# A change to a kernel

A Trainium2 kernel in raw Bass. Each change is traced through the code before it is run; then its result is given, and at the end why.

## The inputs

The reference program's inputs, by name, type and shape:

~~~text
x: float32 [4, 512, 256]
ctx_1024: float32 [4, 64, 256]
L0_attn_query_proj: float32 [16, 16, 256]
L0_attn_key_proj: float32 [16, 16, 256]
L0_attn_value_proj: float32 [16, 64, 256]
L0_attn_output_proj: float32 [256, 16, 64]
L0_xattn_fm_w: float32 [16, 16]
L0_xattn_fm_b: float32 [16]
L0_xattn_fc_w: float32 [256, 512]
L0_xattn_fc_b: float32 [256]
L0_ffn_W_r: float32 [256, 256]
L0_ffn_W_k: float32 [256, 256]
L0_ffn_W_v: float32 [256, 256]
L0_ffn_mu_r: float32 [256]
L0_ffn_mu_k: float32 [256]
~~~

## The kernel

This version passes the check below. Parts that the changes do not touch are left out, as marked.

~~~python
from contextlib import ExitStack
import concourse.bass as bass
from concourse import mybir
F32 = mybir.dt.float32
F32R = mybir.dt.float32r
ALU = mybir.AluOpType
ACT = mybir.ActivationFunctionType
AX_X = mybir.AxisListType.X
P = 128
B, N, D = 4, 512, 256
H, KD, VD = 16, 16, 64
L, FE = 64, 32
EPS = 1e-5
DC = D // P
NT = N // P
NP = H // 2
# ... lines 17 to 27 stand in the diff
    (3, "qk", 0, (1, 1)), (4, "qk_lo", 0, (1, 1)),
# ... lines 29 to 46 stand in the diff
    (41, "fr", -1, (0,)), (42, "fk", -1, (0,)),
# ... lines 48 to 53 stand in the diff
FIRST = [
    ("ln1", 0, (0,)), ("ln1", 0, (1,)), ("cut", 0, ("qk",)),
    ("t1", 0, (0,)), ("t1_lo", 0, (0,)), ("t1", 0, (1,)), ("t1_lo", 0, (1,)),
    ("qk", 0, (0, 0)), ("qk_lo", 0, (0, 0)), ("qk", 0, (0, 1)), ("qk_lo", 0, (0, 1)),
# ... lines 58 to 64 stand in the diff
    for r in range(B + 1):
        for step in range(STEPS):
            stages = [(name, r + off, args) for at, name, off, args in sorted(PLAN, key=lambda e: e[0])
                      if at == step and 0 <= r + off < B]
            rounds.append((r * STEPS + step, stages))
    return rounds
def bank_uses(steps):
    uses, n = {}, 0
    for _, stages in steps:
        for unit in stages:
# ... lines 75 to 78 left out
def build(nc, x, ctx_t, wqk, wv, wo, fm_t, fm_b, wfc, fc_b, wffn, mu, ident, sign, out):
    steps = schedule()
    uses = bank_uses(steps)
    with ExitStack() as ctx:
        def sb(name, shape, dt=F32):
# ... lines 84 to 96 stand in the diff
        id_sb = sb("id_sb", [P, P])
        sign_sb = sb("sign_sb", [P, 1])
        power = sb("power", [P, 2])
        xn = [sb("xn1", [P, 2, D]), sb("xn23", [P, 2, D])]
        stats = [sb("stats1", [P, 2, 6]), sb("stats23", [P, 2, 6])]
        mv = [sb("mv1", [P, 2, 2]), sb("mv23", [P, 2, 2])]
        nmean = [sb("nmean1", [P, 2]), sb("nmean23", [P, 2])]
# ... lines 104 to 110 stand in the diff
        nmax = sb("nmax", [P, E_RING])
        esum = sb("esum", [P, 2 * E_RING])
        rsum = sb("rsum", [P, 4, 2])
        ot_hi, ot_lo = sb("ot_hi", [P, 4, N], F32R), sb("ot_lo", [P, 4, N], F32R)
# ... lines 115 to 149 stand in the diff
        dve_chain, pool_chain = sem("dve_chain"), sem("pool_chain")
        xt_hi_ready, qk_hi_ready = sem("xt_hi_ready"), sem("qk_hi_ready")
        scores_ready, nmax_ready, exp_ready = sem("scores_ready"), sem("nmax_ready"), sem("exp_ready")
# ... lines 153 to 158 stand in the diff
        block = ctx.enter_context(nc.Block())
        def bank(unit):
            return m_bank[uses[unit][0]]
# ... lines 162 to 164 left out
        def wait_emptied(eng, unit):
            i, before = uses[unit]
            eng.wait_ge(emptied[i], before + 1)
        def wait_bank(eng, unit):
# ... lines 169 to 174 stand in the diff
            high = (g - OE_LAG) // 8 if g >= OE_LAG and (g - OE_LAG) % 8 == 0 else None
            keep = lambda n, top: n if n is not None and n < top else None
            return keep(scale, TILES // 2), keep(weigh, TILES // 2), keep(high, B * NP)
        @block.sync
        def _(sp):
            xv = x.rearrange("(t p) d -> p t d", p=P)
            sp.dma_start(x_sb[:, 0:NT, :], xv[:, 0:NT, :]).then_inc(x_in[0], 16)
# ... lines 182 to 189 stand in the diff
                for s in range(2):
                    sp.dma_start(fm_sb[h * KD:(h + 1) * KD, h // 4, h % 4, s, :], fm_t).then_inc(fm_in, 16)
# ... lines 192 to 200 stand in the diff
                if b:
                    for i in range(STACK):
# ... lines 203 to 209 stand in the diff
                    sp.wait_ge(stack_out[o][p // 4], 64 * (b + 1))
                    if n >= STACK and o == 0:
                        sp.wait_ge(scores_ready, 8 * (n - STACK + 1))
                    rows = stacked[o, p // 4].rearrange("h k i n -> (h k i) n")
                    at = (p % 4) * P
# ... lines 215 to 229 stand in the diff
                pe.matmul(dst, a_hi, b_hi, start=first, stop=False)
                pe.matmul(dst, a_lo, b_hi, start=False, stop=False)
                return pe.matmul(dst, a_hi, b_lo, start=False, stop=last)
            def scores(g):
                n, j = g // 8, g % 8
                m, par = j // 2, j % 2
# ... lines 236 to 238 left out
                if g >= S_BANKS:
                    pe.wait_ge(exp_ready, g - S_BANKS + 1)
                rows = slice(64 * par, 64 * par + 64)
                pe.matmul(s_bank[g % S_BANKS][:, :], k_st[rows, n % STACK, m * P:(m + 1) * P],
# ... lines 243 to 253 stand in the diff
                def t(b, half):
                    unit = (f"t{k}", b, (half,))
# ... lines 256 to 261 left out
                    for c in range(DC):
                        for t2 in range(2):
                            mm = pe.transpose(bank(unit)[:, c * HALF + t2 * P:c * HALF + (t2 + 1) * P],
# ... lines 265 to 279 left out
            def v(b, hh, m):
# ... lines 281 to 285 left out
                for d in range(DC):
                    mm = matmul3(bank(unit)[:, :], xt_hi[:, d, m * P:(m + 1) * P], xt_lo[:, d, m * P:(m + 1) * P],
                                 wv_hi[:, d, hh * 512:(hh + 1) * 512], wv_lo[:, d, hh * 512:(hh + 1) * 512],
                                 d == 0, d == DC - 1)
                mm.then_inc(filled[uses[unit][0]], 1)
            def op(b, hh, tt):
                unit = ("op", b, (hh, tt))
# ... lines 293 to 299 stand in the diff
                        mm = matmul3(bank(unit)[:, t2 * D:(t2 + 1) * D], ot_hi[:, p, at:at + P], ot_lo[:, p, at:at + P],
                                     wo_hi[:, 4 * hh + p, :], wo_lo[:, 4 * hh + p, :], p == 0, p == 3)
                mm.then_inc(filled[uses[unit][0]], 1)
            def kf_(b, gg):
                unit = ("kf", b, (gg,))
                wait_bank(pe, unit)
                pe.wait_ge(fm_ready, 1)
                pe.wait_ge(ctx_in, 16)
                for i in range(2):
                    mm = pe.matmul(bank(unit)[:, i * HALF:(i + 1) * HALF],
# ... lines 310 to 312 left out
            def kv(b):
                unit = ("kv", b, ())
                wait_bank(pe, unit)
                for gg in range(2):
                    wait_emptied(pe, ("kf", 0, (gg,)))
                for i in range(4):
                    mm = pe.transpose(bank(unit)[:, i * P:(i + 1) * P], kf[:, i, b].rearrange("p r l -> p (r l)"),
                                      id_sb[:, :])
                mm.then_inc(filled[uses[unit][0]], 1)
            def z(b, half, gg):
# ... lines 323 to 332 stand in the diff
                wait_bank(pe, unit)
                wait_emptied(pe, ("z", b, (t // 2, gg)))
                if t == 0:
                    pe.wait_ge(kblk_ready, b + 1)
                for i in range(2):
                    mm = pe.matmul(bank(unit)[:, i * HALF:(i + 1) * HALF],
                                   qf[:, 2 * gg + i, (t % 2) * P:(t % 2 + 1) * P],
                                   kblk[:, 2 * gg + i].rearrange("p h l -> p (h l)"), start=True, stop=True)
                mm.then_inc(filled[uses[unit][0]], 1)
            def pt(b, t, gg):
                unit = ("pt", b, (t, gg))
                wait_bank(pe, unit)
# ... lines 345 to 351 stand in the diff
                wait_bank(pe, unit)
                for t in (2 * half, 2 * half + 1):
                    wait_emptied(pe, ("pt", b, (t, gg)))
                wait_emptied(pe, ("kv", b, ()))
                for i in range(2):
                    for q in range(2):
                        pair = 4 * gg + 2 * i + q
                        mm = pe.matmul(bank(unit)[64 * q:64 * q + 64, i * HALF:(i + 1) * HALF], vblk[:, pair, :],
                                       pt_sb[:, pair, :], start=True, stop=True)
                mm.then_inc(filled[uses[unit][0]], 1)
            def fc(b, half):
                unit = ("fc", b, (half,))
                wait_bank(pe, unit)
# ... lines 365 to 375 stand in the diff
                wait_bank(pe, unit)
                pe.wait_ge(mix_ready, 2 * b + half + 1)
                for t2 in range(2):
                    for c in range(DC):
                        mm = pe.matmul(bank(unit)[:, t2 * D:(t2 + 1) * D], mix_r[:, c, t2 * P:(t2 + 1) * P],
                                       wffn_sb[:, 0, c, :], start=(c == 0), stop=(c == DC - 1))
                mm.then_inc(filled[uses[unit][0]], 1)
# ... lines 383 to 413 left out
        def _(act):
# ... lines 415 to 421 left out
            def ot_high(n):
                act.wait_ge(av_done, NT * (n + 1))
# ... lines 424 to 430 stand in the diff
                    act.activation(wqk_hi[:, :, 0:D], wqk_raw[:, :, 0:D], ACT.Copy, scale=KD ** -0.5)
                    act.activation(wqk_hi[:, :, D:], wqk_raw[:, :, D:], ACT.Copy).then_inc(wgt_hi, 1)
# ... lines 433 to 441 stand in the diff
                if b:
                    wait_filled(act, ("v", b - 1, (1, NT - 1)))
                    wait_filled(act, ("qk", b - 1, (1, 1)))
                act.activation(xt_hi[:, :, half * HALF:(half + 1) * HALF],
                               bank(unit)[:, :].rearrange("p (c n) -> p c n", c=DC), ACT.Copy).then_inc(xt_hi_ready, 1)
# ... lines 447 to 460 stand in the diff
                                   bank(unit)[:, :].rearrange("p (h v) -> p h v", h=8), ACT.Copy)\
                       .then_inc(emptied[uses[unit][0]], 1)
            def kf_(b, gg):
                unit = ("kf", b, (gg,))
                wait_filled(act, unit)
                for twice in range(2):
                    for i in range(2):
                        ins = act.activation(kf[:, 2 * gg + i, :, twice, :],
                                             bank(unit)[:, i * HALF:(i + 1) * HALF].rearrange("p (b l) -> p b l", b=B),
                                             ACT.Exp, bias=fmb[:, 0:1])
                ins.then_inc(emptied[uses[unit][0]], 1)
            def t2(b, half):
                unit = ("t2", b, (half,))
                wait_filled(act, unit)
# ... lines 475 to 482 stand in the diff
                if (b, half) != (0, 0):
                    pb, ph = (b, 0) if half else (b - 1, 1)
                    wait_filled(act, ("xs", pb, (2 * ph + 1, gg)))
                act.activation(qf[:, 2 * gg:2 * gg + 2, :], bank(unit)[:, :].rearrange("p (g n) -> p g n", g=2),
                               ACT.Exp, bias=fmb[:, 0:1]).then_inc(emptied[uses[unit][0]], 1)
# ... lines 488 to 494 stand in the diff
                if (b, t) >= (0, 2):
                    pb, ph = (b, 0) if t >= 2 else (b - 1, 1)
                    wait_filled(act, ("pv", pb, (ph, gg)))
                act.activation(pt_sb[:, 4 * gg:4 * gg + 4, (t % 2) * P:(t % 2 + 1) * P],
                               bank(unit)[:, :].rearrange("p (i n) -> p i n", i=4), ACT.Copy)\
                   .then_inc(emptied[uses[unit][0]], 1)
            def pv(b, half, gg):
                unit = ("pv", b, (half, gg))
                wait_filled(act, unit)
# ... lines 504 to 511 stand in the diff
                if b and half == 0:
                    act.wait_ge(mix_ready, 2 * b)
                act.activation(xt3[:, :, 1 + half * HALF:1 + (half + 1) * HALF],
                               bank(unit)[:, :].rearrange("p (c n) -> p c n", c=DC), ACT.Copy)\
                   .then_inc(emptied[uses[unit][0]], 1)
            def fr(b, half):
# ... lines 518 to 522 left out
                act.activation(gate[:, :, :], bank(unit)[:, :].rearrange("p (t d) -> p t d", t=2), ACT.Tanh,
                               scale=0.5).then_inc(emptied[uses[unit][0]], 1)
            def fk(b, half):
                unit = ("fk", b, (half,))
                wait_filled(act, unit)
                if (b, half) != (0, 0):
                    pb, ph = (b, 0) if half else (b - 1, 1)
# ... lines 530 to 536 stand in the diff
                if n is not None:
# ... lines 538 to 544 left out
        def _(dve):
            chained = [0]
            def link(ins):
                chained[0] += 1
                ins.then_inc(dve_chain, 1)
                dve.wait_ge(dve_chain, chained[0])
# ... lines 551 to 555 left out
            def row_sums(n):
                dve.wait_ge(exp_ready, 2 * n + 2)
                at = (2 * n) % (2 * E_RING)
                if n >= 4:
                    dve.wait_ge(v_scaled, n - 3)
# ... lines 561 to 567 stand in the diff
                    dve.wait_ge(wgt_hi, 1)
                    dve.scalar_tensor_tensor(out=wqk_lo[:, :, 0:D], in0=wqk_raw[:, :, 0:D], scalar=KD ** -0.5,
                                             in1=wqk_hi[:, :, 0:D].bitcast(F32), op0=ALU.mult, op1=ALU.subtract)
                    dve.tensor_tensor(wqk_lo[:, :, D:], wqk_raw[:, :, D:], wqk_hi[:, :, D:].bitcast(F32),
                                      ALU.subtract).then_inc(wgt_lo, 1)
                elif which == "v":
# ... lines 574 to 582 stand in the diff
                    i = k > 1
                    count = 2 * b + half if k == 1 else 4 * b + 2 * (k - 2) + half
                    if k == 1:
                        dve.wait_ge(x_in[b], 16)
                    elif k == 2:
                        wait_emptied(dve, ("op", b, (1, half)))
                    else:
                        wait_emptied(dve, ("fc", b, (half,)))
# ... lines 591 to 597 stand in the diff
                    link(ins)
# ... lines 599 to 601 left out
            def t1_lo(b, half):
                unit = ("t1", b, (half,))
                dve.wait_ge(xt_hi_ready, 2 * b + half + 1)
                at = slice(half * HALF, (half + 1) * HALF)
                dve.tensor_tensor(xt_lo[:, :, at], bank(unit)[:, :].rearrange("p (c n) -> p c n", c=DC),
                                  xt_hi[:, :, at].bitcast(F32), ALU.subtract).then_inc(emptied[uses[unit][0]], 1)
# ... lines 608 to 619 stand in the diff
                                    bank(unit)[:, :].rearrange("p (h v) -> p h v", h=8))\
                       .then_inc(emptied[uses[unit][0]], 1)
# ... lines 622 to 628 stand in the diff
                                  x_sb[:, at:at + 2, :], ALU.add).then_inc(emptied[uses[unit][0]], 1)
            def feat(b):
                dve.wait_ge(fm_in, 16 * 25)
# ... lines 632 to 637 stand in the diff
                if b:
                    wait_filled(dve, ("xs", b - 1, (NT - 1, 0)))
                    wait_filled(dve, ("xs", b - 1, (NT - 1, 1)))
                else:
                    dve.wait_ge(consts_set, 2)
                for h in range(4):
                    ins = dve.tensor_scalar(kblk[32 * h:32 * h + 32, :, h, :], kf[32 * h:32 * h + 32, :, b, 0, :],
# ... lines 645 to 649 left out
                for q in range(2):
                    ins = dve.tensor_copy(vblk[64 * q:64 * q + 64, :, q * FE:(q + 1) * FE],
                                          v4[64 * q:64 * q + 64, :, q, :])
                ins.then_inc(emptied[uses[unit][0]], 1)
            def xs(b, t, gg):
                unit = ("xs", b, (t, gg))
                wait_filled(dve, unit)
# ... lines 657 to 672 stand in the diff
                dve.reciprocal(xrec[:, n % 4, :], xsum[:, n % 4, :]).then_inc(xrec_ready, 1)
            def fc(b, half):
# ... lines 675 to 688 stand in the diff
                    wait_filled(dve, ("fk", pb, (ph,)))
                cur = xt3[:, :, 1 + half * HALF:1 + (half + 1) * HALF]
                prev = xt3[:, :, half * HALF:(half + 1) * HALF]
                link(dve.tensor_tensor(mix_k[:, :, :], cur, prev, ALU.subtract))
                for c in range(DC):
                    ins = dve.scalar_tensor_tensor(out=mix_r[:, c, :], in0=mix_k[:, c, :], scalar=mu_sb[:, 0, c:c + 1],
                                                   in1=prev[:, c, :], op0=ALU.mult, op1=ALU.add)
                link(ins)
                for c in range(DC):
                    ins = dve.scalar_tensor_tensor(out=mix_k[:, c, :], in0=mix_k[:, c, :], scalar=mu_sb[:, 1, c:c + 1],
                                                   in1=prev[:, c, :], op0=ALU.mult, op1=ALU.add)
                ins.then_inc(mix_ready, 1)
            def fv(b, half):
# ... lines 702 to 708 stand in the diff
                wait_emptied(dve, unit)
# ... lines 710 to 715 stand in the diff
                n, _, pair = lagged(g)
# ... lines 717 to 726 left out
        def _(pool):
# ... lines 728 to 740 left out
            def norm_apply(k):
                def ln(b, half):
# ... lines 743 to 747 left out
                    if k == 1 and count:
                        pb, ph = (b, 0) if half else (b - 1, 1)
                        wait_filled(pool, ("t1", pb, (ph,)))
                    elif k > 1 and count:
# ... lines 752 to 765 stand in the diff
                return ln
# ... lines 767 to 773 stand in the diff
                wait_emptied(pool, ("fk", b, (half,)))
                pool.tensor_tensor(kact[:, :, :], kact[:, :, :], kact[:, :, :], ALU.mult).then_inc(kact_ready, 1)
            parts = {"ln1": norm_apply(1), "ln2": norm_apply(2), "ln3": norm_apply(3), "xn": xn_, "fk": fk}
# ... lines 777 to 815 left out
~~~

## The check

Each version is built for the chip and then run in the instruction-level simulator with its race detector on. The run must end, and the outputs must be finite and agree with the reference within bounds. A version can fail by a data race, a semaphore race, a deadlock, NaN or inf, wrong values, a read of memory that it has not written, or a refusal by the build. The simulator fills memory that was never written with NaN and refuses most reads of bytes that still belong to an earlier tile.

## Change 1, to the kernel above

~~~diff
--- before.py
+++ after.py
@@ -17,11 +17,13 @@
 HALF = N // 2
 STEPS = NP * NT * 2
 TILES = B * STEPS
-S_BANKS, MISC_BANKS = 3, 4
+S_BANKS, AV_BANKS, MISC_BANKS = 3, 2, 3
 E_RING = 8
+X_RING = 3
 STACK = 4
 AV_LAG, SCALE_LAG = 6, 2
 OE_LAG = 2 * NT + AV_LAG - 1
+X_TILES = 3
 BANKED = {"t1", "qk", "v", "op", "t2", "kv", "kf", "z", "xs", "pt", "pv", "fc", "t3", "fr", "fk", "fv"}
 PLAN = [
     (1, "qk", 0, (1, 0)), (2, "qk_lo", 0, (1, 0)),
@@ -29,18 +31,18 @@
     (1, "ld", 0, (3,)), (9, "ld", 0, (4,)), (17, "ld", 0, (5,)), (25, "ld", 0, (6,)), (33, "ld", 0, (7,)),
     (8, "op", -1, (1, 0)), (9, "ln2", -1, (0,)), (10, "op", -1, (1, 1)), (12, "ln2", -1, (1,)),
     (6, "kv", -1, ()),
-    (7, "v", 0, (1, 0)), (9, "v", 0, (1, 1)), (12, "t2", -1, (0,)), (16, "t2", -1, (1,)),
+    (7, "v", 0, (1, 0)), (9, "v", 0, (1, 1)), (12, "t2", -1, (0,)), (13, "t2_lo", -1, (0,)), (17, "t2_lo", -1, (1,)), (16, "t2", -1, (1,)),
     (13, "v", 0, (1, 2)), (14, "z", -1, (0, 0)), (15, "z", -1, (0, 1)),
     (17, "v", 0, (1, 3)), (22, "z", -1, (1, 0)), (23, "z", -1, (1, 1)),
     (18, "xs", -1, (0, 0)), (19, "xs", -1, (0, 1)), (20, "xs", -1, (1, 0)), (21, "xs", -1, (1, 1)),
     (20, "xn", -1, (0, 0)), (21, "xn", -1, (0, 1)), (22, "xn", -1, (1, 0)), (23, "xn", -1, (1, 1)),
     (23, "pt", -1, (0, 0)), (24, "pt", -1, (0, 1)), (25, "xs", -1, (2, 0)), (25, "pt", -1, (1, 0)),
     (26, "xs", -1, (2, 1)), (26, "pt", -1, (1, 1)), (27, "xn", -1, (2, 0)), (28, "xn", -1, (2, 1)),
-    (27, "pv", -1, (0, 0)), (28, "pv", -1, (0, 1)),
+    (27, "pv", -1, (0, 0)), (28, "pv", -1, (0, 1)), (28, "pv_lo", -1, (0, 0)), (29, "pv_lo", -1, (0, 1)),
     (28, "xs", -1, (3, 0)), (29, "xs", -1, (3, 1)), (30, "xn", -1, (3, 0)), (31, "xn", -1, (3, 1)),
     (30, "pt", -1, (2, 0)), (31, "pt", -1, (2, 1)), (31, "fc", -1, (0,)), (32, "ln3", -1, (0,)),
     (33, "pt", -1, (3, 0)), (34, "pt", -1, (3, 1)), (35, "t3", -1, (0,)), (36, "mix", -1, (0,)),
-    (35, "pv", -1, (1, 0)), (36, "pv", -1, (1, 1)), (38, "fc", -1, (1,)), (39, "ln3", -1, (1,)),
+    (35, "pv", -1, (1, 0)), (36, "pv", -1, (1, 1)), (36, "pv_lo", -1, (1, 0)), (37, "pv_lo", -1, (1, 1)), (38, "fc", -1, (1,)), (39, "ln3", -1, (1,)),
     (33, "ln1", 1, (0,)), (38, "ln1", 1, (1,)),
     (37, "t1", 1, (0,)), (38, "t1_lo", 1, (0,)), (39, "t1", 1, (1,)), (40, "t1_lo", 1, (1,)),
     (40, "op", 0, (0, 0)), (42, "op", 0, (0, 1)),
@@ -48,6 +50,7 @@
     (43, "t3", -1, (1,)), (44, "mix", -1, (1,)),
     (44, "qk", 1, (0, 0)), (45, "qk_lo", 1, (0, 0)), (46, "qk", 1, (0, 1)), (47, "qk_lo", 1, (0, 1)),
     (48, "fv", -1, (0,)), (50, "fr", -1, (1,)), (51, "fk", -1, (1,)), (57, "fv", -1, (1,)),
+    (60, "x_load", 2, ()),
     (52, "ld", 1, (0,)), (53, "ld", 1, (1,)), (57, "ld", 1, (2,)),
     (52, "v", 1, (0, 0)), (54, "v", 1, (0, 1)), (59, "v", 1, (0, 2)), (61, "v", 1, (0, 3)),
 ]
@@ -58,7 +61,7 @@
     ("ld", 0, (0,)), ("ld", 0, (1,)), ("ld", 0, (2,)),
     ("cut", 0, ("v",)),
     ("v", 0, (0, 0)), ("v", 0, (0, 1)), ("v", 0, (0, 2)), ("v", 0, (0, 3)),
-    ("feat", 0, ()), ("kf", 0, (0,)), ("kf", 0, (1,)), ("cut", 0, ("o",)),
+    ("feat", 0, ()), ("kf", 0, (0,)), ("kf", 0, (1,)), ("cut", 0, ("fc",)), ("cut", 0, ("o",)),
 ]
 def schedule():
     rounds = [(-1, FIRST)]
@@ -84,13 +87,14 @@
             return ctx.enter_context(nc.sbuf_tensor(name, shape, dt))
         def sem(name):
             return ctx.enter_context(nc.semaphore(name))
-        x_sb = sb("x_sb", [P, B * NT, D])
+        x_sb = sb("x_sb", [P, X_RING * NT, D])
         wqk_hi, wqk_lo = sb("wqk_hi", [P, DC, 2 * H * KD], F32R), sb("wqk_lo", [P, DC, 2 * H * KD], F32R)
         wv_hi, wv_lo = sb("wv_hi", [P, DC, H * VD], F32R), sb("wv_lo", [P, DC, H * VD], F32R)
         wo_hi, wo_lo = sb("wo_hi", [P, NP, D], F32R), sb("wo_lo", [P, NP, D], F32R)
-        wfc_sb = sb("wfc_sb", [P, 4, D])
+        wfc_hi, wfc_lo = sb("wfc_hi", [P, 4, D], F32R), sb("wfc_lo", [P, 4, D], F32R)
         wffn_sb = sb("wffn_sb", [P, 3, DC, D])
         fm_sb = sb("fm_sb", [P, 2, 4, 2, KD])
+        fm_hi, fm_lo = sb("fm_hi", [P, 2, P], F32R), sb("fm_lo", [P, 2, P], F32R)
         fmb = sb("fmb", [P, 1])
         fcb = sb("fcb", [P, D])
         mu_sb = sb("mu_sb", [P, 2, DC])
@@ -104,7 +108,7 @@
         veps = [sb("veps1", [P, 2]), sb("veps23", [P, 2])]
         rstd = [sb("rstd1", [P, 2]), sb("rstd23", [P, 2])]
         xt_hi, xt_lo = sb("xt_hi", [P, DC, N], F32R), sb("xt_lo", [P, DC, N], F32R)
-        qkt_hi, qkt_lo = sb("qkt_hi", [P, 2, N], F32R), sb("qkt_lo", [P, 2, N], F32R)
+        qkt_hi, qkt_lo = sb("qkt_hi", [P, N], F32R), sb("qkt_lo", [P, N], F32R)
         q_st, k_st = sb("q_st", [P, STACK, N], F32R), sb("k_st", [P, STACK, N], F32R)
         v_sb = sb("v_sb", [P, NT, H, VD])
         e_sb = sb("e_sb", [P, E_RING, N])
@@ -115,35 +119,38 @@
         kf = sb("kf", [P, 4, B, 2, L])
         kblk = sb("kblk", [P, 4, 4, L])
         vblk = sb("vblk", [P, NP, 2 * FE])
-        xt2 = sb("xt2", [P, DC, HALF])
+        xt2_hi, xt2_lo = sb("xt2_hi", [P, DC, HALF], F32R), sb("xt2_lo", [P, DC, HALF], F32R)
         qf = sb("qf", [P, 4, HALF])
-        sx = sb("sx", [P, 4, 512])
+        sx = sb("sx", [P, X_TILES, 512])
         xmax = sb("xmax", [P, 4, 8])
         xsum = sb("xsum", [P, 4, 8])
         xrec = sb("xrec", [P, 4, 8])
         pt_sb = sb("pt_sb", [P, NP, HALF])
-        oxt = sb("oxt", [P, 4, HALF])
+        oxt_hi, oxt_lo = sb("oxt_hi", [P, 4, HALF], F32R), sb("oxt_lo", [P, 4, HALF], F32R)
         xt3 = sb("xt3", [P, DC, 1 + N])
         mix_r, mix_k = sb("mix_r", [P, DC, HALF]), sb("mix_k", [P, DC, HALF])
         gate = sb("gate", [P, 2, D])
         kact = sb("kact", [P, DC, HALF])
         wqk_raw = qf[:, :, :].rearrange("p g n -> p (g n)").rearrange("p (c n) -> p c n", c=DC)
-        wv_raw = sx[:, :, :].rearrange("p g n -> p (g n)").rearrange("p (c n) -> p c n", c=DC)
-        wo_raw = pt_sb
-        ctx_sb = oxt[:, 0:2, :]
+        wfc_raw = qf
+        wv_raw = pt_sb[:, :, :].rearrange("p g n -> p (g n)").rearrange("p (c n) -> p c n", c=DC)
+        wo_raw = v_sb[:, :, H // 2:, :].rearrange("p t h v -> p t (h v)")
+        as_raw = "p (t i) n -> p t (i n)"
+        ctx_sb = mix_r
         s_bank = [ctx.enter_context(nc.psum_tensor(f"s_bank{i}", [P, 512], F32)) for i in range(S_BANKS)]
-        av_bank = ctx.enter_context(nc.psum_tensor("av_bank", [P, 512], F32))
+        av_bank = [ctx.enter_context(nc.psum_tensor(f"av_bank{i}", [P, 512], F32)) for i in range(AV_BANKS)]
         m_bank = [ctx.enter_context(nc.psum_tensor(f"m_bank{i}", [P, 512], F32)) for i in range(MISC_BANKS)]
         stacked = nc.dram_tensor("stacked", (2, 2, 8, 4, KD, N), F32, kind="Internal").ap()
         x_in = [sem(f"x_in{b}") for b in range(B)]
-        wqk_in, wv_in, wo_in, id_in = sem("wqk_in"), sem("wv_in"), sem("wo_in"), sem("id_in")
+        wqk_in, wv_in, wo_in, wfc_in, id_in = (sem(f"{n}_in") for n in ("wqk", "wv", "wo", "wfc", "id"))
         fm_zero, fm_in, ctx_in, post_in = sem("fm_zero"), sem("fm_in"), sem("ctx_in"), sem("post_in")
         stack_in = [[sem(f"{o}_stack_in{i}") for i in range(STACK)] for o in "qk"]
         stack_out = [[sem(f"{o}_parts_out{c}") for c in range(2)] for o in "qk"]
-        res_out = sem("res_out")
+        res_out = [sem(f"res_out{i}") for i in range(2)]
         filled = [sem(f"filled{i}") for i in range(MISC_BANKS)]
         emptied = [sem(f"emptied{i}") for i in range(MISC_BANKS)]
-        consts_set, wgt_hi, wgt_lo, fm_ready = sem("consts_set"), sem("wgt_hi"), sem("wgt_lo"), sem("fm_ready")
+        consts_set, wgt_hi, wgt_lo, fm_ready, fm_cut = (
+            sem("consts_set"), sem("wgt_hi"), sem("wgt_lo"), sem("fm_ready"), sem("fm_cut"))
         var_ready = [sem("var_ready1"), sem("var_ready23")]
         rstd_ready = [sem("rstd_ready1"), sem("rstd_ready23")]
         xn_ready = [sem("xn_ready1"), sem("xn_ready23")]
@@ -153,6 +160,7 @@
         rsum_ready, v_scaled, av_done = sem("rsum_ready"), sem("v_scaled"), sem("av_done")
         ot_hi_ready, ot_ready = sem("ot_hi_ready"), sem("ot_ready")
         bias_added, kblk_ready = sem("bias_added"), sem("kblk_ready")
+        xt2_hi_ready, oxt_hi_ready = sem("xt2_hi_ready"), sem("oxt_hi_ready")
         xexp_ready, xrec_ready, xp_ready = sem("xexp_ready"), sem("xrec_ready"), sem("xp_ready")
         mix_ready, relu_ready, kact_ready, res_ready = (sem("mix_ready"), sem("relu_ready"),
                                                         sem("kact_ready"), sem("res_ready"))
@@ -169,6 +177,8 @@
             i, before = uses[unit]
             if before:
                 eng.wait_ge(emptied[i], before)
+        def x_at(b, half):
+            return b % X_RING * NT + 2 * half
         def lagged(g):
             scale = (g - SCALE_LAG) // 2 if g >= SCALE_LAG and (g - SCALE_LAG) % 2 == 0 else None
             weigh = (g - AV_LAG) // 2 if g >= AV_LAG and (g - AV_LAG) % 2 == 0 else None
@@ -182,8 +192,8 @@
             sp.dma_start(wqk_raw, wqk).then_inc(wqk_in, 16)
             sp.dma_start(id_sb[:], ident).then_inc(id_in, 16)
             sp.dma_start(wv_raw, wv).then_inc(wv_in, 16)
-            sp.dma_start(wo_raw[:], wo).then_inc(wo_in, 16)
-            sp.dma_start(ctx_sb, ctx_t).then_inc(ctx_in, 16)
+            sp.dma_start(wo_raw, wo.rearrange(as_raw, i=2)).then_inc(wo_in, 16)
+            sp.dma_start(ctx_sb[:], ctx_t).then_inc(ctx_in, 16)
             sp.dma_start(sign_sb[:], sign).then_inc(fm_in, 16)
             sp.wait_ge(fm_zero, 1)
             for h in range(8):
@@ -192,9 +202,10 @@
                 sp.dma_start(fmb[h * KD:(h + 1) * KD, :], fm_b).then_inc(fm_in, 16)
             sp.dma_start(fcb[:], fc_b.partition_broadcast(P)).then_inc(post_in, 16)
             sp.dma_start(mu_sb[:], mu).then_inc(post_in, 16)
-            sp.dma_start(wfc_sb[:], wfc).then_inc(post_in, 16)
+            sp.wait_ge(wgt_lo, 1)
+            sp.dma_start(wfc_raw[:], wfc).then_inc(wfc_in, 16)
             sp.dma_start(wffn_sb[:], wffn).then_inc(post_in, 16)
-            for b in range(1, B):
+            for b in range(1, X_RING):
                 sp.dma_start(x_sb[:, b * NT:(b + 1) * NT, :], xv[:, b * NT:(b + 1) * NT, :]).then_inc(x_in[b], 16)
             def qk_lo(b, c, o):
                 wait_emptied(sp, ("qk", b, (c, o)))
@@ -203,7 +214,7 @@
                         sp.wait_ge(stack_in[o][i], 16 * ((b - 1) * 2 + c + 1))
                 for blk in range(4):
                     part = (qkt_hi, qkt_lo)[blk % 2 if o == 0 else blk // 2]
-                    sp.dma_start(stacked[o, c, :, blk], part[:, o, :].bitcast(F32)).then_inc(stack_out[o][c], 16)
+                    sp.dma_start(stacked[o, c, :, blk], part[:, :].bitcast(F32)).then_inc(stack_out[o][c], 16)
             def ld(b, p):
                 n = b * NP + p
                 for o, st in ((0, q_st), (1, k_st)):
@@ -215,15 +226,22 @@
                     sp.dma_start(st[:, n % STACK, :].bitcast(F32), rows[at:at + P, :]).then_inc(stack_in[o][n % STACK], 16)
             def fv(b, half):
                 sp.wait_ge(res_ready, 2 * b + half + 1)
-                t = b * NT + 2 * half
+                t, at = b * NT + 2 * half, x_at(b, half)
                 sp.dma_start(out.rearrange("(t p) d -> p t d", p=P)[:, t:t + 2, :],
-                             x_sb[:, t:t + 2, :]).then_inc(res_out, 16)
-            parts = {"qk_lo": qk_lo, "ld": ld, "fv": fv}
+                             x_sb[:, at:at + 2, :]).then_inc(res_out[half], 16)
+            def x_load(b):
+                if b >= X_RING:
+                    for half in range(2):
+                        sp.wait_ge(res_out[half], 16 * (b - X_RING + 1))
+                    sp.dma_start(x_sb[:, x_at(b, 0):x_at(b, 0) + NT, :], xv[:, b * NT:(b + 1) * NT, :])\
+                      .then_inc(x_in[b], 16)
+            parts = {"x_load": x_load, "qk_lo": qk_lo, "ld": ld, "fv": fv}
             for g, stages in steps:
                 for name, b, args in stages:
                     if name in parts:
                         parts[name](b, *args)
-            sp.wait_ge(res_out, 16 * 2 * B)
+            for half in range(2):
+                sp.wait_ge(res_out[half], 16 * B)
         @block.tensor
         def _(pe):
             def matmul3(dst, a_hi, a_lo, b_hi, b_lo, first, last):
@@ -243,11 +261,11 @@
                           q_st[rows, n % STACK, :], start=True, stop=True).then_inc(scores_ready, 1)
             def weigh(n):
                 m, p = n % NT, (n // NT) % NP
-                if m == 0 and n:
-                    pe.wait_ge(ot_ready, n // NT)
+                if m == 0 and n // NT >= AV_BANKS:
+                    pe.wait_ge(ot_ready, n // NT - AV_BANKS + 1)
                 pe.wait_ge(v_scaled, n + 1)
                 for par in range(2):
-                    mm = pe.matmul(av_bank[64 * par:64 * par + 64, :], v_sb[:, m, 2 * p + par, :],
+                    mm = pe.matmul(av_bank[n // NT % AV_BANKS][64 * par:64 * par + 64, :], v_sb[:, m, 2 * p + par, :],
                                    e_sb[:, (2 * n + par) % E_RING, :], start=(m == 0), stop=(m == NT - 1))
                 mm.then_inc(av_done, 1)
             def transposed(k):
@@ -293,7 +311,7 @@
                 wait_bank(pe, unit)
                 pe.wait_ge(ot_ready, b * NP + 4 * hh + 4)
                 if b == 0 and hh == 0:
-                    pe.wait_ge(wgt_lo, 3)
+                    pe.wait_ge(wgt_lo, 4)
                 for t2 in range(2):
                     at = (2 * tt + t2) * P
                     for p in range(4):
@@ -323,10 +341,11 @@
                 unit = ("z", b, (half, gg))
                 wait_bank(pe, unit)
                 wait_emptied(pe, ("t2", b, (half,)))
+                if b == 0:
+                    pe.wait_ge(fm_cut, 2)
                 for i in range(2):
-                    mm = pe.matmul(bank(unit)[:, i * HALF:(i + 1) * HALF],
-                                   fm_sb[:, i].rearrange("p h s e -> p (h s e)"), xt2[:, gg, :],
-                                   start=True, stop=True)
+                    mm = matmul3(bank(unit)[:, i * HALF:(i + 1) * HALF], fm_hi[:, i], fm_lo[:, i],
+                                 xt2_hi[:, gg, :], xt2_lo[:, gg, :], True, True)
                 mm.then_inc(filled[uses[unit][0]], 1)
             def xs(b, t, gg):
                 unit = ("xs", b, (t, gg))
@@ -345,7 +364,7 @@
                 n = 8 * b + 2 * t + gg
                 pe.wait_ge(xp_ready, n + 1)
                 for i in range(4):
-                    mm = pe.transpose(bank(unit)[:, i * P:(i + 1) * P], sx[:, n % 4, i * P:(i + 1) * P], id_sb[:, :])
+                    mm = pe.transpose(bank(unit)[:, i * P:(i + 1) * P], sx[:, n % X_TILES, i * P:(i + 1) * P], id_sb[:, :])
                 mm.then_inc(filled[uses[unit][0]], 1)
             def pv(b, half, gg):
                 unit = ("pv", b, (half, gg))
@@ -365,11 +384,12 @@
                 for gg in range(2):
                     wait_emptied(pe, ("pv", b, (half, gg)))
                 if b == 0:
-                    pe.wait_ge(post_in, 64)
+                    pe.wait_ge(post_in, 48)
                 for t2 in range(2):
                     for i in range(4):
-                        mm = pe.matmul(bank(unit)[:, t2 * D:(t2 + 1) * D], oxt[:, i, t2 * P:(t2 + 1) * P],
-                                       wfc_sb[:, i, :], start=(i == 0), stop=(i == 3))
+                        at = slice(t2 * P, (t2 + 1) * P)
+                        mm = matmul3(bank(unit)[:, t2 * D:(t2 + 1) * D], oxt_hi[:, i, at], oxt_lo[:, i, at],
+                                     wfc_hi[:, i, :], wfc_lo[:, i, :], i == 0, i == 3)
                 mm.then_inc(filled[uses[unit][0]], 1)
             def fr(b, half):
                 unit = ("fr", b, (half,))
@@ -424,7 +444,7 @@
                 if n >= 4:
                     last = (n // 4 - 1)
                     wait_filled(act, ("op", last // 2, (last % 2, 1)))
-                act.activation(ot_hi[:, n % 4, :], av_bank[:, :], ACT.Copy).then_inc(ot_hi_ready, 1)
+                act.activation(ot_hi[:, n % 4, :], av_bank[n % AV_BANKS][:, :], ACT.Copy).then_inc(ot_hi_ready, 1)
             def cut(b, which):
                 if which == "qk":
                     act.wait_ge(wqk_in, 16)
@@ -433,9 +453,16 @@
                 elif which == "v":
                     act.wait_ge(wv_in, 16)
                     act.activation(wv_hi[:, :, :], wv_raw, ACT.Copy).then_inc(wgt_hi, 1)
+                elif which == "fc":
+                    act.wait_ge(wfc_in, 16)
+                    act.activation(wfc_hi[:, :, :], wfc_raw[:, :, :], ACT.Copy).then_inc(wgt_hi, 1)
                 else:
                     act.wait_ge(wo_in, 16)
-                    act.activation(wo_hi[:, :, :], wo_raw[:, :, :], ACT.Copy).then_inc(wgt_hi, 1)
+                    act.activation(wo_hi[:, :, :].rearrange(as_raw, i=2), wo_raw, ACT.Copy).then_inc(wgt_hi, 1)
+            def feat(b):
+                act.wait_ge(fm_ready, 1)
+                act.activation(fm_hi[:, :, :], fm_sb[:, :, :, :, :].rearrange("p g h s e -> p g (h s e)"), ACT.Copy)\
+                   .then_inc(fm_cut, 1)
             def t1(b, half):
                 unit = ("t1", b, (half,))
                 wait_filled(act, unit)
@@ -447,14 +474,16 @@
             def qk(b, c, o):
                 unit = ("qk", b, (c, o))
                 wait_filled(act, unit)
-                n = 2 * b + c
-                if n:
-                    act.wait_ge(stack_out[o][(n - 1) % 2], 64 * ((n - 1) // 2 + 1))
-                act.activation(qkt_hi[:, o, :], bank(unit)[:, :], ACT.Copy).then_inc(qk_hi_ready, 1)
+                if (b, c, o) != (0, 0, 0):
+                    n = 4 * b + 2 * c + o - 1
+                    act.wait_ge(stack_out[n % 2][n // 2 % 2], 64 * (n // 4 + 1))
+                act.activation(qkt_hi[:, :], bank(unit)[:, :], ACT.Copy).then_inc(qk_hi_ready, 1)
             def v(b, hh, m):
                 if m % 2 == 0:
                     unit = ("v", b, (hh, m))
                     wait_filled(act, unit)
+                    if b == 0 and hh:
+                        act.wait_ge(wgt_lo, 4)
                     if b:
                         act.wait_ge(av_done, NT * ((b - 1) * NP + 4 * hh + 4))
                     act.activation(v_sb[:, m, 8 * hh:8 * hh + 8, :],
@@ -475,8 +504,8 @@
                 if (b, half) != (0, 0):
                     pb, ph = (b, 0) if half else (b - 1, 1)
                     wait_filled(act, ("z", pb, (ph, 1)))
-                act.activation(xt2[:, :, :], bank(unit)[:, :].rearrange("p (c n) -> p c n", c=DC), ACT.Copy)\
-                   .then_inc(emptied[uses[unit][0]], 1)
+                act.activation(xt2_hi[:, :, :], bank(unit)[:, :].rearrange("p (c n) -> p c n", c=DC), ACT.Copy)\
+                   .then_inc(xt2_hi_ready, 1)
             def z(b, half, gg):
                 unit = ("z", b, (half, gg))
                 wait_filled(act, unit)
@@ -488,7 +517,7 @@
             def xs(b, t, gg):
                 n = 8 * b + 2 * t + gg
                 wait_emptied(act, ("xs", b, (t, gg)))
-                act.activation(sx[:, n % 4, :], sx[:, n % 4, :], ACT.Exp).then_inc(xexp_ready, 1)
+                act.activation(sx[:, n % X_TILES, :], sx[:, n % X_TILES, :], ACT.Exp).then_inc(xexp_ready, 1)
             def pt(b, t, gg):
                 unit = ("pt", b, (t, gg))
                 wait_filled(act, unit)
@@ -504,8 +533,8 @@
                 if (b, half) != (0, 0):
                     pb, ph = (b, 0) if half else (b - 1, 1)
                     wait_filled(act, ("fc", pb, (ph,)))
-                act.activation(oxt[:, 2 * gg:2 * gg + 2, :], bank(unit)[:, :].rearrange("p (i n) -> p i n", i=2),
-                               ACT.Copy).then_inc(emptied[uses[unit][0]], 1)
+                act.activation(oxt_hi[:, 2 * gg:2 * gg + 2, :], bank(unit)[:, :].rearrange("p (i n) -> p i n", i=2),
+                               ACT.Copy).then_inc(oxt_hi_ready, 1)
             def t3(b, half):
                 unit = ("t3", b, (half,))
                 wait_filled(act, unit)
@@ -530,7 +559,7 @@
                     wait_filled(act, ("fv", pb, (ph,)))
                 act.activation(kact[:, :, :], bank(unit)[:, :].rearrange("p (c n) -> p c n", c=DC), ACT.Relu)\
                    .then_inc(emptied[uses[unit][0]], 1)
-            parts = {"cut": cut, "t1": t1, "qk": qk, "v": v, "kf": kf_, "t2": t2, "z": z, "xs": xs, "pt": pt,
+            parts = {"cut": cut, "feat": feat, "t1": t1, "qk": qk, "v": v, "kf": kf_, "t2": t2, "z": z, "xs": xs, "pt": pt,
                      "pv": pv, "t3": t3, "fr": fr, "fk": fk}
             for g, stages in steps:
                 _, _, n = lagged(g)
@@ -561,7 +590,7 @@
                 dve.reciprocal(rsum[:, n % 4, :], esum[:, at:at + 2]).then_inc(rsum_ready, 1)
             def ot_low(n):
                 dve.wait_ge(ot_hi_ready, n + 1)
-                dve.tensor_tensor(ot_lo[:, n % 4, :], av_bank[:, :], ot_hi[:, n % 4, :].bitcast(F32), ALU.subtract)\
+                dve.tensor_tensor(ot_lo[:, n % 4, :], av_bank[n % AV_BANKS][:, :], ot_hi[:, n % 4, :].bitcast(F32), ALU.subtract)\
                    .then_inc(ot_ready, 1)
             def cut(b, which):
                 if which == "qk":
@@ -574,9 +603,14 @@
                     dve.wait_ge(wgt_hi, 2)
                     dve.tensor_tensor(wv_lo[:, :, :], wv_raw, wv_hi[:, :, :].bitcast(F32), ALU.subtract)\
                        .then_inc(wgt_lo, 1)
+                elif which == "fc":
+                    dve.wait_ge(wgt_hi, 3)
+                    dve.tensor_tensor(wfc_lo[:, :, :], wfc_raw[:, :, :], wfc_hi[:, :, :].bitcast(F32), ALU.subtract)\
+                       .then_inc(wgt_lo, 1)
                 else:
-                    dve.wait_ge(wgt_hi, 3)
-                    dve.tensor_tensor(wo_lo[:, :, :], wo_raw[:, :, :], wo_hi[:, :, :].bitcast(F32), ALU.subtract)\
+                    dve.wait_ge(wgt_hi, 4)
+                    dve.tensor_tensor(wo_lo[:, :, :].rearrange(as_raw, i=2), wo_raw,
+                                      wo_hi[:, :, :].bitcast(F32).rearrange(as_raw, i=2), ALU.subtract)\
                        .then_inc(wgt_lo, 1)
             def norm_stats(k):
                 def ln(b, half):
@@ -591,7 +625,7 @@
                     if count:
                         dve.wait_ge(xn_ready[i], count)
                     for t2 in range(2):
-                        ins = dve.bn_stats(stats[i][:, t2, :], x_sb[:, b * NT + 2 * half + t2, :])
+                        ins = dve.bn_stats(stats[i][:, t2, :], x_sb[:, x_at(b, half) + t2, :])
                     link(ins)
                     for t2 in range(2):
                         ins = dve.bn_aggr(mv[i][:, t2, :], stats[i][:, t2, :])
@@ -608,12 +642,14 @@
             def qk_lo(b, c, o):
                 unit = ("qk", b, (c, o))
                 dve.wait_ge(qk_hi_ready, 4 * b + 2 * c + o + 1)
-                dve.tensor_tensor(qkt_lo[:, o, :], bank(unit)[:, :], qkt_hi[:, o, :].bitcast(F32), ALU.subtract)\
+                dve.tensor_tensor(qkt_lo[:, :], bank(unit)[:, :], qkt_hi[:, :].bitcast(F32), ALU.subtract)\
                    .then_inc(emptied[uses[unit][0]], 1)
             def v(b, hh, m):
                 if m % 2:
                     unit = ("v", b, (hh, m))
                     wait_filled(dve, unit)
+                    if b == 0 and hh:
+                        dve.wait_ge(wgt_lo, 4)
                     if b:
                         dve.wait_ge(av_done, NT * ((b - 1) * NP + 4 * hh + 4))
                     dve.tensor_copy(v_sb[:, m, 8 * hh:8 * hh + 8, :],
@@ -622,7 +658,7 @@
             def op(b, hh, tt):
                 unit = ("op", b, (hh, tt))
                 wait_filled(dve, unit)
-                at = b * NT + 2 * tt
+                at = x_at(b, tt)
                 if hh:
                     wait_emptied(dve, ("op", b, (0, tt)))
                 dve.tensor_tensor(x_sb[:, at:at + 2, :], bank(unit)[:, :].rearrange("p (t d) -> p t d", t=2),
@@ -632,6 +668,20 @@
                 dve.tensor_scalar(fm_sb[:, :, :, 1, :].rearrange("p g h e -> p (g h) e"),
                                   fm_sb[:, :, :, 1, :].rearrange("p g h e -> p (g h) e"), -1.0, None, ALU.mult)
                 dve.tensor_tensor(fmb[:, :], fmb[:, :], sign_sb[:, :], ALU.mult).then_inc(fm_ready, 1)
+                dve.wait_ge(fm_cut, 1)
+                dve.tensor_tensor(fm_lo[:, :, :], fm_sb[:, :, :, :, :].rearrange("p g h s e -> p g (h s e)"),
+                                  fm_hi[:, :, :].bitcast(F32), ALU.subtract).then_inc(fm_cut, 1)
+            def t2_lo(b, half):
+                unit = ("t2", b, (half,))
+                dve.wait_ge(xt2_hi_ready, 2 * b + half + 1)
+                dve.tensor_tensor(xt2_lo[:, :, :], bank(unit)[:, :].rearrange("p (c n) -> p c n", c=DC),
+                                  xt2_hi[:, :, :].bitcast(F32), ALU.subtract).then_inc(emptied[uses[unit][0]], 1)
+            def pv_lo(b, half, gg):
+                unit = ("pv", b, (half, gg))
+                dve.wait_ge(oxt_hi_ready, 4 * b + 2 * half + gg + 1)
+                at = slice(2 * gg, 2 * gg + 2)
+                dve.tensor_tensor(oxt_lo[:, at, :], bank(unit)[:, :].rearrange("p (i n) -> p i n", i=2),
+                                  oxt_hi[:, at, :].bitcast(F32), ALU.subtract).then_inc(emptied[uses[unit][0]], 1)
             def kv(b):
                 unit = ("kv", b, ())
                 wait_filled(dve, unit)
@@ -657,16 +707,16 @@
                 n = 8 * b + 2 * t + gg
                 src = bank(unit)[:, :].rearrange("p (h l) -> p h l", h=8)
                 link(dve.tensor_reduce(xmax[:, n % 4, :], src, AX_X, ALU.max, negate=True))
-                if n >= 4:
-                    pb, r = (n - 4) // 8, (n - 4) % 8
+                if n >= X_TILES:
+                    pb, r = (n - X_TILES) // 8, (n - X_TILES) % 8
                     wait_filled(dve, ("pt", pb, (r // 2, r % 2)))
-                dve.tensor_tensor(sx[:, n % 4, :].rearrange("p (h l) -> p h l", h=8), src,
+                dve.tensor_tensor(sx[:, n % X_TILES, :].rearrange("p (h l) -> p h l", h=8), src,
                                   xmax[:, n % 4, :].unsqueeze(2).broadcast_to([P, 8, L]), ALU.add)\
                    .then_inc(emptied[uses[unit][0]], 1)
             def xn_(b, t, gg):
                 n = 8 * b + 2 * t + gg
                 dve.wait_ge(xexp_ready, n + 1)
-                link(dve.tensor_reduce(xsum[:, n % 4, :], sx[:, n % 4, :].rearrange("p (h l) -> p h l", h=8),
+                link(dve.tensor_reduce(xsum[:, n % 4, :], sx[:, n % X_TILES, :].rearrange("p (h l) -> p h l", h=8),
                                        AX_X, ALU.add))
                 if n >= 4:
                     dve.wait_ge(xp_ready, n - 3)
@@ -675,14 +725,14 @@
                 unit = ("fc", b, (half,))
                 wait_filled(dve, unit)
                 dve.wait_ge(bias_added, 2 * b + half + 1)
-                at = b * NT + 2 * half
+                at = x_at(b, half)
                 dve.tensor_tensor(x_sb[:, at:at + 2, :], bank(unit)[:, :].rearrange("p (t d) -> p t d", t=2),
                                   x_sb[:, at:at + 2, :], ALU.add).then_inc(emptied[uses[unit][0]], 1)
             def mix(b, half):
                 wait_emptied(dve, ("t3", b, (half,)))
                 n = 2 * b + half
                 if n == 0:
-                    dve.wait_ge(post_in, 64)
+                    dve.wait_ge(post_in, 48)
                 if n:
                     pb, ph = (b, 0) if half else (b - 1, 1)
                     wait_filled(dve, ("fr", pb, (ph,)))
@@ -702,7 +752,7 @@
                 unit = ("fv", b, (half,))
                 wait_filled(dve, unit)
                 wait_emptied(dve, ("fr", b, (half,)))
-                at = b * NT + 2 * half
+                at = x_at(b, half)
                 dve.scalar_tensor_tensor(out=gate[:, :, :], in0=gate[:, :, :], scalar=1.0,
                                          in1=bank(unit)[:, :].rearrange("p (t d) -> p t d", t=2),
                                          op0=ALU.add, op1=ALU.mult).then_inc(emptied[uses[unit][0]], 1)
@@ -710,6 +760,7 @@
                 dve.scalar_tensor_tensor(out=x_sb[:, at:at + 2, :], in0=gate[:, :, :], scalar=0.5,
                                          in1=x_sb[:, at:at + 2, :], op0=ALU.mult, op1=ALU.add).then_inc(res_ready, 1)
             parts = {"cut": cut, "ln1": norm_stats(1), "ln2": norm_stats(2), "ln3": norm_stats(3), "t1_lo": t1_lo,
+                     "t2_lo": t2_lo, "pv_lo": pv_lo,
                      "qk_lo": qk_lo, "v": v, "op": op, "feat": feat, "kv": kv, "xs": xs, "xn": xn_, "fc": fc,
                      "mix": mix, "fv": fv}
             for g, stages in steps:
@@ -752,14 +803,14 @@
                         pk, pb, ph = (k, b, 0) if half else (2, b, 1) if k == 3 else (3, b - 1, 1)
                         wait_filled(pool, (f"t{pk}", pb, (ph,)))
                     for t2 in range(2):
-                        ins = pool.tensor_scalar(xn[i][:, t2, :], x_sb[:, b * NT + 2 * half + t2, :],
+                        ins = pool.tensor_scalar(xn[i][:, t2, :], x_sb[:, x_at(b, half) + t2, :],
                                                  nmean[i][:, t2:t2 + 1], rstd[i][:, t2:t2 + 1], ALU.add, ALU.mult)
                     ins.then_inc(xn_ready[i], 1)
                     if k == 2:
                         pool.wait_ge(xn_ready[i], count + 1)
                         if count == 0:
-                            pool.wait_ge(post_in, 64)
-                        at = b * NT + 2 * half
+                            pool.wait_ge(post_in, 48)
+                        at = x_at(b, half)
                         pool.tensor_tensor(x_sb[:, at:at + 2, :], x_sb[:, at:at + 2, :],
                                            fcb[:, :].unsqueeze(1).broadcast_to([P, 2, D]), ALU.add)\
                             .then_inc(bias_added, 1)
@@ -767,7 +818,7 @@
             def xn_(b, t, gg):
                 n = 8 * b + 2 * t + gg
                 pool.wait_ge(xrec_ready, n + 1)
-                sx3 = sx[:, n % 4, :].rearrange("p (h l) -> p h l", h=8)
+                sx3 = sx[:, n % X_TILES, :].rearrange("p (h l) -> p h l", h=8)
                 pool.tensor_tensor(sx3, sx3, xrec[:, n % 4, :].unsqueeze(2).broadcast_to([P, 8, L]), ALU.mult)\
                     .then_inc(xp_ready, 1)
             def fk(b, half):
~~~

### Trace

1. The diff, hunk by hunk.
- Constants: `MISC_BANKS` 4→3, `AV_BANKS = 2`, `X_RING = 3`, `X_TILES = 3`.
- `PLAN`: adds `t2_lo`, `pv_lo`, `x_load`. `FIRST`: adds cut "fc".
- SBUF: `x_sb` has 12 tiles, `qkt` one plane, `sx` three slots; hi/lo pairs for wfc, fm, xt2, oxt; raw weights alias `qf`, `pt_sb`, upper `v_sb`; `ctx_sb` aliases `mix_r`.
- Semaphores: `wfc_in`, `fm_cut`, `xt2_hi_ready`, `oxt_hi_ready`, `res_out[2]`; `post_in` 64→48; `wgt_lo` up to 4.
- Sync: wfc load after `wgt_lo`, x ring load, per-half `res_out`.
- PE: two `av_bank`s, `matmul3` in z and fc, `sx` index `n % X_TILES`.
- ACT/DVE: hi copies and low parts, `fm_cut`, the x tile wait `n >= X_TILES`.
- Pool: `x_at`, `sx` slot.

2. Space. PSUM: 3 + 2 + 3 = 8 banks, exactly 8. SBUF per partition, large tensors in KiB: x 12, wqk 8, wv 16, wo 16, wfc 8, wffn 6, fm 3, fcb 1, id 0.5, xn 4, xt 8, qkt 4, q/k_st 16, v 16, e 16, ot 16, kf 8, kblk 4, vblk 2, xt2 4, qf 4, sx 6, pt 8, oxt 8, mix 4, gate 2, kact 2 make 202.5 KiB = 207360 bytes. `xt3` adds 4104 (4128 padded to 32), small tensors about 1024 padded: 212512. The usable space is about 208 KiB, about 212,800 bytes. It fits, by about 300 bytes.

3. Startup loads. `sp.wait_ge(wgt_lo, 1)` precedes the wfc DMA into `qf`. `wgt_lo` 1 comes from the last DVE read of `wqk_raw`, itself after `wgt_hi` 1 from ACT, so both readers are done. That wait needs `wqk_in` and the earlier x load, both issued before it: no cycle. `post_in` now counts fcb, mu, wffn = 48, matching the three printed waits. `fm_in` is 1 + 24 = 25 DMAs, unchanged.

4. Aliases. Does v overwrite `wo_raw`? The hh=0 copies write heads 0–7; hh=1 copies wait `wgt_lo` 4, after both reads of `wo_raw`. Closed for the printed writers; the pool's scaling lines are left out. `qf` is next written by ACT z, after `filled` z, which follows PE's wait on t2 emptied by DVE `t2_lo`, queued behind DVE cut "fc". `fm_cut`: ACT brings it to 1, DVE waits 1 and brings 2, PE waits 2. Closed.

5. Low parts. `t2_lo` waits `xt2_hi_ready` 2b+half+1, and ACT gives that only after `filled` of the preceding z pair, so `xt2_lo` is not overwritten under PE. `pv_lo` follows the same way from fc. ACT and DVE use each bank in turn, which the Trainium skill's PSUM page requires by bank and quadrant.

6. `qkt` single plane. For (b,c,o) = (0,0,1), n = 0 gives `stack_out[0][0]` ≥ 64, four DMAs × 16. For (0,1,0), n = 1 gives `stack_out[1][0]` ≥ 64. The previous plane is fully stored first. Closed.

7. x ring. `x_load` with offset 2: r = 0 gives b = 2, skipped, the DMA being inside `if b >= X_RING`; r = 1 gives b = 3, waiting `res_out[half]` ≥ 16. The SP issues fv(0,·) at steps 48 and 57, before 60. Closed.

8. av banks. Pair k waits `ot_ready` ≥ k−1, so the pair two back has been read by ACT and DVE. Closed.

9. Cross attention with three tiles. DVE xs now has `if n >= X_TILES:` and waits `filled` of pt number n−3. In batch 0, n = 3 is xs(0,(1,1)) at step 21 of round 1. It waits filled of pt(0,(0,0)), which PE issues at step 23. Can PE reach and run that pt while DVE stands at step 21? Its `xp_ready` ≥ 1 needs DVE xn 0, at step 20, ahead of the block. That input is available.

10. The bank of that pt. Sorted by step, stable in listing order, the banked units are: 18 xs0, 19 xs1, 20 xs2, 21 xs3, 22 z(1,0), 23 z(1,1), 23 pt0. The z entries are listed before the pt entry, and `ld`, `xn`, `t2_lo` are not in `BANKED`. From xs3 to pt0 is a distance of 3 units. The body of `bank_uses` is left out; its counter `n` and the use of `uses[unit]` as (bank, uses before) fit a rotation over `MISC_BANKS`. With such a rotation of 3, pt0 has the bank of xs3. With 4, pt0 had xs2's bank.

11. The waits with that bank i and k earlier uses before xs3:
- PE pt0: `wait_bank` gives `emptied[i]` ≥ k+1.
- `emptied[i]` reaches k+1 only through xs3's DVE `tensor_tensor` into `sx`.
- In front of that instruction DVE executes `wait_filled(dve, ("pt", 0, (0, 0)))`, that is `filled[i]` ≥ k+2.
- `filled[i]` reaches k+2 only at the end of pt0 on PE.
Each waits for the other. The `tensor_reduce` for `xmax` does not empty the bank.

12. Does anything let it escape? z(1,0) uses xs1's bank and z(1,1) uses xs2's bank, both emptied by DVE at steps 19 and 20, so PE arrives at pt0 or stops earlier. ACT also stands at xs 3, since it waits `emptied` of the same unit. Engines run their streams in order, so DVE cannot pass its wait. In the older form the first wait was at n = 4, step 25, for pt0 at step 23, which is harmless. The cycle does not depend on timing.

13. Remaining places: xs6 at step 28 waits pt3 at 26, already issued. xs7 at 29 waits pt4 at 30, whose bank, three units back (pv01, xs6, xs7, pt4), is pv01's and is emptied by `pv_lo` at step 29. In the PLAN order that `pv_lo` precedes xs7. No second cycle there.

14. Weighing. Space, aliases, counts and the new low parts close. The one fault is the cycle between DVE xs3 and PE pt0, certain on every schedule if banks rotate by `MISC_BANKS`, and met in round 1 before any output of batch 0. The forecast is a deadlock; the residual doubt is the unprinted body of `bank_uses`.

Verdict before the run: it deadlocks (chance of passing: 6 in 100).

### Result

The version deadlocked.

~~~text
DeadlockException: Deadlock detected!
simulate(): machine quiescent with 22 timeline(s) still parked — deadlock:
  core 0 I-1149: parked on SemWait { wait: SyncWait { sync_type: semaphore, id: 130, ant_name: Some("emptied0"), wait_mode: sem_ge_imm, wait_value: Some(15), wait_reg: None }, receive_overhead_ns: 12 }
  core 0 I-220: parked on SemWait { wait: SyncWait { sync_type: semaphore, id: 148, ant_name: Some("scores_ready"), wait_mode: sem_ge_imm, wait_value: Some(96), wait_reg: None }, receive_overhead_ns: 0 }
  core 0 I-3717: parked on SemWait { wait: SyncWait { sync_type: semaphore, id: 130, ant_name: Some("emptied0"), wait_mode: sem_ge_imm, wait_value: Some(15), wait_reg: None }, receive_overhead_ns: 8 }
  core 0 I-5154: parked on SemWait { wait: SyncWait { sync_type: semaphore, id: 127, ant_name: Some("filled0"), wait_mode: sem_ge_imm, wait_value: Some(16), wait_reg: None }, receive_overhead_ns: 7 }
  core 0 I-6709: parked on SemWait { wait: SyncWait { sync_type: semaphore, id: 161, ant_name: Some("xrec_ready"), wait_mode: sem_ge_imm, wait_value: Some(2), wait_reg: None }, receive_overhead_ns: 35 }
[cut]
~~~

## Trying a fix

Step 11 of the trace found it. PE waits `emptied0` ≥ 15 for `pt` (0, 0), DVE waits `filled0` ≥ 16 inside `xs` (1, 1), and ACT's exponential likely waits `emptied0` ≥ 15 too. Pool's `xrec_ready` ≥ 2 lies behind DVE. `pt` (0, 0) must precede `xs` (1, 1); a fourth `sx` slot would not fit.

~~~diff
--- before.py
+++ after.py
@@ -35,7 +35,8 @@
     (13, "v", 0, (1, 2)), (14, "z", -1, (0, 0)), (15, "z", -1, (0, 1)),
     (17, "v", 0, (1, 3)), (22, "z", -1, (1, 0)), (23, "z", -1, (1, 1)),
-    (18, "xs", -1, (0, 0)), (19, "xs", -1, (0, 1)), (20, "xs", -1, (1, 0)), (21, "xs", -1, (1, 1)),
+    (18, "xs", -1, (0, 0)), (19, "xs", -1, (0, 1)), (20, "xs", -1, (1, 0)),
+    (21, "pt", -1, (0, 0)), (21, "xs", -1, (1, 1)),
     (20, "xn", -1, (0, 0)), (21, "xn", -1, (0, 1)), (22, "xn", -1, (1, 0)), (23, "xn", -1, (1, 1)),
-    (23, "pt", -1, (0, 0)), (24, "pt", -1, (0, 1)), (25, "xs", -1, (2, 0)), (25, "pt", -1, (1, 0)),
+    (24, "pt", -1, (0, 1)), (25, "xs", -1, (2, 0)), (25, "pt", -1, (1, 0)),
     (26, "xs", -1, (2, 1)), (26, "pt", -1, (1, 1)), (27, "xn", -1, (2, 0)), (28, "xn", -1, (2, 1)),
     (27, "pv", -1, (0, 0)), (28, "pv", -1, (0, 1)), (28, "pv_lo", -1, (0, 0)), (29, "pv_lo", -1, (0, 1)),
~~~

`pt` (0, 0) now takes the bank of `xs` (0, 0), emptied at step 18, and needs only `xn` (0, 0) of step 20. The wait in `xs` (1, 1) then looks back in the PE stream. Units three apart in the new order, including the last round, show no other cycle; `xs` (3, 1) still waits forward, but that `pt` takes the bank freed by `pv_lo`. Space and counts stay. The left-out lines and a fault hidden so far are the remaining risk. Chance of passing: 83 in 100.

The patched version passed the check.

The pass confirms that moving `pt` (0, 0) ahead of `xs` (1, 1) cures the loop; the patched version was not run on a chip. Banks, rings and low parts stay. That `pt` (0, 0) must precede `xs` (1, 1) was too strong: by the same bank count, one place earlier in the unit order, still behind `xs` (1, 1), it would take the bank of `xs` (1, 0), already emptied, and the loop would be gone as well (not run). The move gives up slack: `pt` (0, 0) follows `xn` (0, 0) by one step instead of three. `xs` (3, 1) at 29 still waits for `pt` (2, 0) at 30, safe only while `pv_lo` (0, 1) stays ahead of it.

## Why change 1 failed

The deciding rule, from the code, is that `wait_ge` blocks its engine's stream: a stage must not wait, before it empties its bank, for a later unit that needs that bank. Before the change the tile wait began at n = 4, at step 25, with `pt` (0, 0) at 23 and four banks, so it looked back. A chip would hang on the same waits (not run).

The trace in hindsight. Steps 9 to 11 decided it, and they hold. The rotation rested on the left-out body of `bank_uses`; the deadlock on one bank, and the pass once `pt` (0, 0) was moved, bear it out. The build reached simulation, so the space total of step 2, whose 1024 bytes for small tensors was an estimate, is settled as fitting. Step 13's reading of `xs` (3, 1) agrees with the pass, since the patched version keeps that forward wait.

To carry over. When a change cuts a bank rotation or a tile ring, or moves stages, list the units in sorted order and check that no stage waits, before emptying its bank, for a later unit that needs that same bank or that stands in its engine's stream behind one that does.
